# A change to a kernel

A Trainium2 kernel in raw Bass. Each change is traced through the code before it is run; then its result is given, and at the end why.

## The inputs

From the reference program:

~~~python
kernel_name = 'mk_flamingo_gated_d4_seqx_r8_6bf2c6'
~~~

The reference program's inputs, by name, type and shape:

~~~text
x: float32 [128, 64, 128]
ctx_1024: float32 [128, 64, 128]
mask_Bx1xSxS2_if1: int32 [128, 1, 64, 64]
mask_BxS2_ik0: int32 [128, 64]
mask_Bx1xSxS2_ik1: int32 [128, 1, 64, 64]
g_xattn: float32 [4]
g_ffn: float32 [4]
L0_xattn_Wq: float32 [128, 128]
L0_xattn_Wk: float32 [128, 128]
L0_xattn_Wv: float32 [128, 128]
L0_xattn_Wo: float32 [128, 128]
L0_xattn_bo: float32 [128]
L0_ffn_expert_embeddings: float32 [8, 128]
L0_ffn_first_linear: float32 [8, 256, 128]
L0_ffn_second_linear: float32 [8, 128, 256]
L1_xattn_Wq: float32 [128, 128]
L1_xattn_Wk: float32 [128, 128]
L1_xattn_Wv: float32 [128, 128]
L1_xattn_Wo: float32 [128, 128]
L1_ffn_gate_w: float32 [128, 16]
L1_ffn_gate_b: float32 [16]
L1_ffn_shared_wg: float32 [128, 64]
L1_ffn_shared_wu: float32 [128, 64]
L1_ffn_shared_wd: float32 [64, 128]
L1_ffn_experts_wg: float32 [16, 128, 64]
L1_ffn_experts_wu: float32 [16, 128, 64]
L1_ffn_experts_wd: float32 [16, 64, 128]
L2_xattn_Wq: float32 [128, 128]
L2_xattn_bq: float32 [128]
L2_xattn_Wk: float32 [128, 128]
L2_xattn_bk: float32 [128]
L2_xattn_Wv: float32 [128, 128]
L2_xattn_bv: float32 [128]
L2_xattn_Wo: float32 [128, 128]
L2_xattn_bo: float32 [128]
L2_ffn_gate_w: float32 [8, 128]
L2_ffn_gate_bias: float32 [8]
L2_ffn_w1: float32 [8, 256, 128]
L2_ffn_w2: float32 [8, 128, 256]
L2_ffn_w3: float32 [8, 256, 128]
L2_ffn_sw1: float32 [256, 128]
L2_ffn_sw2: float32 [128, 256]
L2_ffn_sw3: float32 [256, 128]
L3_xattn_Wv: float32 [128, 128]
L3_xattn_bv: float32 [128]
L3_xattn_Wk: float32 [128, 128]
L3_xattn_bk: float32 [128]
L3_xattn_Wq: float32 [128, 128]
L3_xattn_bq: float32 [128]
L3_xattn_Wo: float32 [128, 128]
L3_xattn_bo: float32 [128]
L3_ffn_Wr: float32 [128, 16]
L3_ffn_br: float32 [16]
L3_ffn_W1: float32 [16, 128, 128]
L3_ffn_b1: float32 [16, 128]
L3_ffn_g1: float32 [16, 128]
L3_ffn_be1: float32 [16, 128]
L3_ffn_W2: float32 [16, 128, 128]
L3_ffn_b2: float32 [16, 128]
~~~

## The kernel

This version passes the check below. Parts that the changes do not touch are left out, as marked.

~~~python
from contextlib import ExitStack
import concourse.bass as bass
from concourse import mybir
F32, F16, BF16 = mybir.dt.float32, mybir.dt.float16, mybir.dt.bfloat16
I32, U32 = mybir.dt.int32, mybir.dt.uint32
ALU, ACT, AX = mybir.AluOpType, mybir.ActivationFunctionType, mybir.AxisListType
LAYERS, D, HEADS, HD, SEQ, BATCH = 4, 128, 16, 8, 64, 128
TOK = BATCH * SEQ
TILE = 128
NT = 4
BLK = NT * TILE
NB = TOK // BLK
EXPERTS = [8, 16, 8, 16]
CAPACITY = -(-TOK // EXPERTS[0])
EPS = 1e-5
MASKED = -1e20
WS = 64.0
SCORE_SCALE = [HD ** -0.5, HD ** -0.5, HD ** -0.5, D ** -0.5]
MOE_COLS = [4096, 3328, 6912, 4096]
MOE_BASE = [sum(MOE_COLS[:i]) for i in range(LAYERS)]
W_AT = [0, MOE_COLS[2], 0, MOE_COLS[2]]
W_COLS = MOE_COLS[2] + MOE_COLS[3]
PIECES = [4, 4, 6, 4]
UNITS = [16, 9, 18, 16]
ROUTE_STEPS = [20, 14, 17, 20]
HW_POOL = [0, 8, 16, 0]
LATE = [1, 1, 1, 2]
# ... lines 28 to 37 left out
RING = [ring_plan(layer) for layer in range(LAYERS)]
RING_ACT = [sum(r) for r in RING]
RING_DVE = [len(r) - sum(r) - 1 for r in RING]
RING_OF = [
# ... lines 42 to 44 left out
     if u < 16 else [40 + 2 * (u - 16), 41 + 2 * (u - 16)] for u in range(18)],
    [[15 + 2 * u if u else 16, min(18 + 2 * u, 47)] for u in range(16)],
]
def turn(mix, attend, prepare, split=None):
    steps = []
    if mix:
        layer, b = mix
        n = UNITS[layer] + LATE[layer] + 1
        names = [("m_start", 0)]
        if layer == 3:
            names += [("m_pre", e) for e in range(EXPERTS[3] + 2)] + [("m_mid", 0)]
        names += [("m_unit", u) for u in range(n)]
        for i, (name, k) in enumerate(names):
            steps.append((0.001 + 0.95 * i / len(names), name, layer, b, k))
        steps.append((0.985, "m_end", layer, b, 0))
    if attend:
        layer, b = attend
        for t in range(NT):
            steps.append((0.0 + 0.06 * t, "q_scores", layer, b, t))
            steps.append((0.24, "q_exp", layer, b, t))
            at = 0.30 + 0.115 * t
            steps.append((at, "q_turn_a", layer, b, t))
            steps.append((at + 0.025, "q_turn_b", layer, b, t))
            steps.append((at + 0.05, "q_pv", layer, b, t))
            steps.append((at + 0.085, "q_oturn", layer, b, t))
            steps.append((at + 0.11, "q_out", layer, b, t))
        steps.append((0.80, "f_norm", layer, b, 0))
        steps.append((0.84, "f_turn", layer, b, 0))
        steps.append((0.87, "f_route", layer, b, 0))
        steps.append((0.96, "f_wturn", layer, b, 0))
    if prepare:
        layer, b = prepare
        steps.append((0.26, "p_load", layer, b, 0))
        steps.append((0.31, "p_norm", layer, b, 0))
        steps.append((0.37, "p_turn", layer, b, 0))
        steps.append((0.41, "p_q", layer, b, 0))
        steps.append((0.45, "p_k", layer, b, 0))
        steps.append((0.79, "p_v", layer, b, 0))
    if split is not None:
        for i in range(PIECES[split]):
            steps.append((0.2 + 0.1 * i, "w_split", split, 0, i))
    steps.sort(key=lambda s: s[0])
    return [s[1:] for s in steps]
def walk(eng, steps, enter):
    def run(sequence):
        for name, layer, b, k in sequence:
            if name in steps:
                steps[name](layer, b, k)
    run([("w_split", 0, 0, i) for i in range(PIECES[0])])
    run(turn(None, None, (0, 0)))
    run(turn(None, (0, 0), (0, 1)))
    for layer in range(LAYERS):
        enter(layer)
        run(turn((layer, 0), (layer, 1), (layer, 2)))
        with eng.Fori(1, NB - 2) as i:
            run(turn((layer, i), (layer, i + 1), (layer, i + 2)))
        last = layer == LAYERS - 1
        run(turn((layer, NB - 2), (layer, NB - 1), None if last else (layer + 1, 0),
                 None if last else layer + 1))
        run(turn((layer, NB - 1), None if last else (layer + 1, 0), None if last else (layer + 1, 1)))
class Signal:
    def __init__(self, sem, per_block):
        self.sem = sem
        self.n = per_block if isinstance(per_block, list) else [per_block] * LAYERS
        self.base = [NB * sum(self.n[:i]) for i in range(LAYERS)]
    def count(self, layer, b, k):
        return b * self.n[layer] + (self.base[layer] + k)
def build(nc, x_in, ctx_in, m0_in, m2_in, m3_in, watt_in, wmoe_in, wrt_in, rows_in, cols_in, bc_in,
          b1_in, b2_in, cst_in, out):
    scratch_q = nc.dram_tensor("scratch_q", (4, 128, BLK), F16).ap()
    scratch_k = nc.dram_tensor("scratch_k", (4, 128, BLK), F16).ap()
    with ExitStack() as ctx:
        def sb(name, shape, dt=F32):
            return ctx.enter_context(nc.sbuf_tensor(name, shape, dt))
        def sem(name):
            return ctx.enter_context(nc.semaphore(name))
# ... lines 121 to 129 left out
        bc = sb("bc", [128, LAYERS * D + 8 + 8])
# ... lines 131 to 180 left out
        r_lg = sb("r_lg", [128, NT, 16])
        r_ex = sb("r_ex", [128, NT, 16])
        r_val = sb("r_val", [128, NT, 16])
        r_key = sb("r_key", [128, NT, 16])
        r_oh = sb("r_oh", [128, 2, NT, 16])
        r_w = sb("r_w", [128, NT, 16])
        r_w2 = sb("r_w2", [128, NT, 16])
        r_rest = sb("r_rest", [128, 2, NT, 16])
        r_top = sb("r_top", [128, NT, 8])
        r_idx = sb("r_idx", [128, NT, 8], U32)
        r_idf = sb("r_idf", [128, NT, 8])
        r_s = sb("r_s", [128, 4, NT])
        r_one = sb("r_one", [128, NT, 8], BF16)
        r_sum = sb("r_sum", [128, 8])
        carry = sb("carry", [128, 8], BF16)
# ... lines 196 to 208 left out
        rsT = sb("rsT", [80, BLK], BF16)
        ps = [ctx.enter_context(nc.psum_tensor(f"ps{i}", [128, 512], F32)) for i in range(8)]
        S, A, T, R, Y = ps[0:2], ps[2], ps[3], ps[4:7], ps[7]
        in_x = [sem("x_loaded_0"), sem("x_loaded_1"), sem("x_loaded_rest")]
        in_c = sem("constants_loaded")
        in_w = sem("expert_weights_loaded")
        w_hi_ok, w_lo_ok, w_cen = sem("w_hi_ready"), sem("w_lo_ready"), sem("w_centred")
# ... lines 216 to 234 left out
        f_xn, f_xT, f_xTs, f_lg = signal("f_normed"), signal("f_turned"), signal("f_xT_saved"), signal("logits_ready")
        rt = signal("route_step", ROUTE_STEPS)
        rt_act = signal("route_act", 1)
# ... lines 238 to 250 left out
        def wait(eng, sig, layer, b, k, apart=False):
            value = sig.count(layer, b, k)
            if not (isinstance(value, int) and value <= 0):
                if apart and not isinstance(value, int):
                    value = eng.to_reg(value)
                    eng.wait_ge(c_dve, 1)
                eng.wait_ge(sig.sem, value)
        def tile_x(b, t, n=1):
            return xs[:, bass.ds((b * NT + t) * D, n * D)]
        def cast_row(ap, n):
            return ap.unsqueeze(2).to_broadcast([ap.shape[0], ap.shape[1], n])
        def wcol(hi, layer, at, n, rows_=128):
# ... lines 263 to 267 left out
        def ring_free(eng, layer, b, k, apart=False):
# ... lines 269 to 285 left out
        def lo_part(eng, layer, b, u):
            m = 64 if layer == 1 and u == 8 else 128
            weighted(eng, layer, b, u)
            wait(eng, hi_ok, layer, b, u + 1)
            wait(eng, y_ok, layer, b, max(u - 1, 0))
            eng.tensor_tensor(h_lo[0:m, u % 2, :], hw[0:m, u % 2, :], h_hi[0:m, u % 2, :], ALU.subtract)\
               .then_inc(lo_ok.sem, 1)
        block = ctx.enter_context(nc.Block())
        @block.sync
        def _(sp):
            def load_x(n, b0, b1_):
                sp.dma_start(xs[:, b0 * NT * D:b1_ * NT * D].rearrange("p (t d) -> p t d", d=D),
                             x_in[b0 * BLK:b1_ * BLK, :].rearrange("(t p) d -> p t d", p=128)).then_inc(in_x[n], 16)
# ... lines 299 to 301 left out
            sp.dma_start(cols[:, :], cols_in).then_inc(in_c, 16)
            sp.dma_start(bc[:, :], bc_in[0, :].partition_broadcast(128)).then_inc(in_c, 16)
            sp.dma_start(rows[:, :], rows_in).then_inc(in_c, 16)
            sp.dma_start(w_rt[:, :], wrt_in).then_inc(in_c, 16)
            sp.dma_start(b1[:, :], b1_in).then_inc(in_c, 16)
            sp.dma_start(b2[:, :], b2_in).then_inc(in_c, 16)
            load_x(1, 1, 2)
            def w_split(layer, b, k):
                if k == 0:
                    if layer:
                        sp.wait_ge(w_lo_ok, sum(PIECES[:layer]))
                        sp.wait_ge(w_hi_ok, sum(PIECES[:layer]))
                    sp.dma_start(staging[:, 0:MOE_COLS[layer]],
                                 wmoe_in[:, MOE_BASE[layer]:MOE_BASE[layer] + MOE_COLS[layer]]).then_inc(in_w, 16)
            def p_load(layer, b, k):
                wait(sp, p_vp, layer, b, 0, apart=True)
                wait(sp, p_kp, layer, b, 0, apart=True)
                sp.dma_start(ctxT[:, :], ctx_in[:, bass.ds(b * BLK, BLK)]).then_inc(ctx_ok.sem, 16)
                if layer == 1:
                    return
                wait(sp, mask_ok, layer, b, 0, apart=True)
                if layer == 2:
                    for half in range(2):
                        sp.dma_start(m_raw[64 * half:64 * half + 64, :, :].rearrange("p (o t) k -> p o (t k)", o=1),
                                     m2_in[bass.ds(b, 1), half, :].partition_broadcast(64))\
                            .then_inc(mask_in.sem, 16)
                else:
                    src = m0_in if layer == 0 else m3_in
                    sp.dma_start(m_raw[:, :, :], src[bass.ds(b * BLK, BLK), :].rearrange("(t p) k -> p t k", p=128))\
                        .then_inc(mask_in.sem, 16)
# ... lines 332 to 342 left out
            def p_k(layer, b, k):
# ... lines 344 to 350 left out
                wait(sp, k_ok, layer, b, 64, apart=True)
            def m_end(layer, b, k):
                if layer == LAYERS - 1:
                    wait(sp, x_mix, layer, b, 1, apart=True)
                    sp.dma_start(out[bass.ds(b * BLK, BLK), :].rearrange("(t p) d -> p t d", p=128),
                                 tile_x(b, 0, NT).rearrange("p (t d) -> p t d", d=D)).then_inc(stored, 16)
            def enter(layer):
                if layer == 0:
                    load_x(2, 2, NB)
            walk(sp, dict(w_split=w_split, p_load=p_load, p_q=p_q, p_k=p_k, m_end=m_end), enter)
            sp.wait_ge(stored, 16 * NB)
        @block.tensor
        def _(pe):
# ... lines 364 to 369 left out
            def enter(layer):
                pe.wait_ge(w_hi_ok, sum(PIECES[:layer + 1]))
                pe.wait_ge(w_lo_ok, sum(PIECES[:layer + 1]))
# ... lines 373 to 416 left out
            def q_turn(layer, b, t, half):
                if half == 0:
                    wait(pe, e_ok, layer, b, t + 1)
                    if t == 0:
                        wait(pe, wt_sv, layer, b, 0)
                    else:
                        wait(pe, ot_sv, layer, b, t)
                else:
                    wait(pe, pt_a, layer, b, t + 1)
                for i in range(4):
                    j = 4 * half + i
                    last = mm(T[:, i * 128:i * 128 + 128], prob[:, t, j * 128:j * 128 + 128], ident,
                              is_transpose=True, start=True, stop=True)
                last.then_inc(pt_ok.sem, 1)
# ... lines 431 to 446 left out
            def q_out(layer, b, t):
# ... lines 448 to 452 left out
                last.then_inc(out_ok.sem, 1)
            def f_turn(layer, b, k):
                wait(pe, f_xn, layer, b, 1)
                wait(pe, x_att, layer, b, 4)
                for t in range(NT):
                    last = mm(A[:, t * 128:t * 128 + 128], xn_f[:, t, :], ident, is_transpose=True, start=True, stop=True)
                last.then_inc(f_xT.sem, 1)
            def f_route(layer, b, k):
                E = EXPERTS[layer]
                at = (0, 8, 24, 32)[layer]
                row = {1: 384, 3: 400}.get(layer)
                wait(pe, f_xTs, layer, b, 1)
                wait(pe, ot_sv, layer, b, 4)
                for t in range(NT):
                    last = mm(T[:, t * E:t * E + E], xnT_f[:, t * 128:t * 128 + 128], w_rt[:, at:at + E],
                              start=True, stop=row is None)
                    if row is not None:
                        last = mm(T[:, t * E:t * E + E], ones_row[:, :], rows[:, row:row + E], start=False, stop=True)
                last.then_inc(f_lg.sem, 1)
                if layer == 0:
                    wait(pe, rt, 0, b, 13)
                    for t in range(NT):
                        o = A[:, 8 * t:8 * t + 8]
                        mm(o, tri[:, :], r_one[:, t, :], start=True, stop=False)
                        for s in range(t):
                            mm(o, ones_bf[:, :], r_one[:, s, :], start=False, stop=False)
                        last = mm(o, ones_bf[:, :], carry[:, :], start=False, stop=True)
                    last.then_inc(cum_ok.sem, 1)
            def f_wturn(layer, b, k):
                n = 3 * EXPERTS[layer]
                wait(pe, w3_ok, layer, b, 1, apart=True)
# ... lines 484 to 487 left out
            def m_start(layer, b, k):
                wait(pe, m_xl, layer, b, 1)
                wait(pe, m_wc, layer, b, 1)
# ... lines 491 to 579 left out
                last.then_inc(filled.sem, 1)
            walk(pe, dict(p_turn=p_turn, p_q=p_q, p_k=p_k, p_v=p_v, q_scores=q_scores,
                          q_turn_a=lambda l, b, t: q_turn(l, b, t, 0), q_turn_b=lambda l, b, t: q_turn(l, b, t, 1),
                          q_pv=q_pv, q_oturn=q_oturn, q_out=q_out, f_turn=f_turn, f_route=f_route, f_wturn=f_wturn,
                          m_start=m_start, m_unit=m_unit, m_pre=m_pre, m_mid=m_mid, m_end=m_end), enter)
        @block.scalar
        def _(sc):
            act_ = nc.scalar.activation
            sc.wait_ge(in_c, 128)
            act_(gate[:, :], bc[:, 520:528], ACT.Tanh).then_inc(c_act, 1)
            def enter(layer):
                if layer == 0:
                    sc.wait_ge(c_dve, 6)
            def w_split(layer, b, k):
                n = MOE_COLS[layer] // PIECES[layer]
                sc.wait_ge(in_w, 16 * (layer + 1))
                w_free(sc, layer)
                if layer == 3:
                    sc.wait_ge(w_cen, 2)
                act_(wcol(1, layer, k * n, n), staging[:, k * n:k * n + n], ACT.Copy, scale=WS).then_inc(w_hi_ok, 1)
# ... lines 600 to 615 left out
            def q_turn_b(layer, b, t):
                wait(sc, pt_ok, layer, b, 2 * t + 2)
                act_(probT[:, t % 2, 4:8, :].rearrange("p j n -> p (j n)"), T[:, :], ACT.Copy).then_inc(pt_b.sem, 1)
            def q_oturn(layer, b, t):
                wait(sc, ot_ok, layer, b, t + 1)
                wait(sc, out_ok, layer, b, t)
                act_(attT[:, :], T[:, 0:128], ACT.Copy).then_inc(ot_sv.sem, 1)
            def f_turn(layer, b, k):
                wait(sc, f_xT, layer, b, 1)
                wait(sc, m_xh, layer, b, 0)
                wait(sc, m_xl, layer, b, 0)
                act_(xnT_f[:, :], A[:, :], ACT.Copy).then_inc(f_xTs.sem, 1)
            def f_route(layer, b, k):
                E = EXPERTS[layer]
                if layer == 1:
                    wait(sc, f_lg, layer, b, 1)
                    wait(sc, rt, layer, b, 0)
                    act_(r_lg[:, :, 0:E], T[:, 0:NT * E].rearrange("p (t e) -> p t e", e=E), ACT.Tanh, scale=0.5)\
                        .then_inc(rt_act.sem, 1)
                else:
                    wait(sc, rt, layer, b, 3)
                    act_(r_ex[:, :, 0:E], r_ex[:, :, 0:E], ACT.Exp).then_inc(rt_act.sem, 1)
            def f_wturn(layer, b, k):
                n = 3 * EXPERTS[layer]
# ... lines 640 to 642 left out
            def m_start(layer, b, k):
                wait(sc, f_xTs, layer, b, 1)
                wait(sc, filled, layer, b, 0)
                wait(sc, y_ok, layer, b, 0)
                act_(x_hi[:, :], xnT_f[:, :], ACT.Copy).then_inc(m_xh.sem, 1)
# ... lines 648 to 681 left out
            def m_mid(layer, b, k):
# ... lines 683 to 685 left out
                act_(act[0:16, 0, :], Y[0:16, :], ACT.Sqrt, bias=eps_col[0:16, :]).then_inc(sd_ok.sem, 1)
            def m_end(layer, b, k):
                wait(sc, y_ok, layer, b, UNITS[layer])
                wait(sc, filled, layer, b, 0)
                act_(yT[:, :], Y[:, :], ACT.Copy).then_inc(yT_ok.sem, 1)
            walk(sc, dict(w_split=w_split, p_turn=p_turn, p_q=p_q, p_k=p_k, q_exp=q_exp, q_turn_b=q_turn_b,
                          q_oturn=q_oturn, f_turn=f_turn, f_route=f_route, f_wturn=f_wturn, m_start=m_start,
                          m_unit=m_unit, m_pre=m_pre, m_mid=m_mid, m_end=m_end), enter)
        @block.vector
        def _(ve):
# ... lines 696 to 731 left out
            ve.wait_ge(c_dve, 6)
            def enter(layer):
                if layer == 0:
                    ve.wait_ge(in_x[2], 16)
            def w_split(layer, b, k):
                n = MOE_COLS[layer] // PIECES[layer]
                if k == 0 and layer == 3:
                    ve.wait_ge(in_w, 16 * (layer + 1))
                    w1 = staging[:, 0:2048].rearrange("p (e h) -> p e h", h=D)
                    v.tensor_reduce(w_mean[:, :], w1, AX.X, ALU.add).then_inc(w_cen, 1)
                    ve.wait_ge(w_cen, 1)
                    v.scalar_tensor_tensor(out=w1, in0=cast_row(w_mean[:, :], D), scalar=-1.0 / D, in1=w1,
                                           op0=ALU.mult, op1=ALU.add).then_inc(w_cen, 1)
                ve.wait_ge(w_hi_ok, sum(PIECES[:layer]) + k + 1)
                w_free(ve, layer)
                v.scalar_tensor_tensor(out=wcol(0, layer, k * n, n), in0=staging[:, k * n:k * n + n], scalar=WS,
                                       in1=wcol(1, layer, k * n, n), op0=ALU.mult, op1=ALU.subtract).then_inc(w_lo_ok, 1)
            def moments(layer, b, st, mv, stat, mom, var):
                wait(ve, mom, layer, b, 0, apart=True)
                for t in range(NT):
                    last = v.bn_stats(st[:, t, :], tile_x(b, t))
                last.then_inc(stat.sem, 1)
                wait(ve, stat, layer, b, 1, apart=True)
                wait(ve, var, layer, b, 0, apart=True)
                for t in range(NT):
                    last = v.bn_aggr(mv[:, t, :], st[:, t, :])
                last.then_inc(mom.sem, 1)
            def normed(layer, b, xn, mv, r, rstd, done, turned):
                wait(ve, rstd, layer, b, 1)
                wait(ve, turned, layer, b, 0)
                for t in range(NT):
                    last = v.tensor_scalar(xn[:, t, :], tile_x(b, t), mv[:, t, 0:1], r[:, t:t + 1],
                                           ALU.subtract, ALU.mult)
                last.then_inc(done.sem, 1)
            def p_load(layer, b, k):
                if layer == 3:
                    wait(ve, mask_in, layer, b, 16)
                    wait(ve, s_mul, layer, b, 0)
                    v.tensor_scalar(m_mul[:, :, :], m_raw[:, :, :], 0.0, None, ALU.not_equal).then_inc(mask_ok.sem, 1)
            def p_norm(layer, b, k):
                if layer:
                    wait(ve, x_mix, layer - 1, b, 1, apart=True)
                elif isinstance(b, int):
                    ve.wait_ge(in_x[b], 16)
                wait(ve, p_xn, layer, b, 0, apart=True)
                moments(layer, b, p_st, p_mv, p_stat, p_mom, p_var)
                normed(layer, b, xn_a, p_mv, p_rs, p_rstd, p_xn, p_xT)
            def split(layer, b, bank, hl, col, hi, lo, in_dram):
                wait(ve, hi, layer, b, 1)
                wait(ve, in_dram, layer, b, 0)
                v.scalar_tensor_tensor(out=hl[:, 1, :], in0=bank[:, :], scalar=cols[:, col:col + 1], in1=hl[:, 0, :],
                                       op0=ALU.add, op1=ALU.subtract).then_inc(lo.sem, 1)
            def p_q(layer, b, k):
                split(layer, b, S[1], q_hl, 2 * layer, p_qh, p_ql, q_scr)
            def p_k(layer, b, k):
                split(layer, b, S[0], k_hl, 2 * layer + 1, p_kh, p_kl, k_scr)
            def p_v(layer, b, k):
# ... lines 789 to 826 left out
            def q_pv(layer, b, t):
# ... lines 828 to 840 left out
                last.then_inc(o_ok.sem, 1)
            def q_out(layer, b, t):
                wait(ve, out_ok, layer, b, t + 1)
                x = tile_x(b, t)
                v.scalar_tensor_tensor(out=x, in0=A[:, 0:128], scalar=gate[:, layer:layer + 1], in1=x,
                                       op0=ALU.mult, op1=ALU.add).then_inc(x_att.sem, 1)
            def f_norm(layer, b, k):
                wait(ve, x_att, layer, b, 4, apart=True)
                wait(ve, f_xn, layer, b, 0, apart=True)
                moments(layer, b, f_st, f_mv, f_stat, f_mom, f_var)
                normed(layer, b, xn_f, f_mv, f_rs, f_rstd, f_xn, f_xT)
            def f_route(layer, b, k):
                E = EXPERTS[layer]
                step = [0]
                def then(ins, wait_apart=False):
                    step[0] += 1
                    ins.then_inc(rt.sem, 1)
                    wait(ve, rt, layer, b, step[0], wait_apart)
                lg, ex, val, key = r_lg[:, :, 0:E], r_ex[:, :, 0:E], r_val[:, :, 0:E], r_key[:, :, 0:E]
                oh, w, w2 = r_oh[:, :, :, 0:E], r_w[:, :, 0:E], r_w2[:, :, 0:E]
                wait(ve, f_lg, layer, b, 1)
                if layer == 1:
                    wait(ve, rt_act, layer, b, 1, apart=layer == 0)
                    then(v.tensor_scalar(val, lg, 0.5, 0.5, ALU.mult, ALU.add), True)
                    key = val
                else:
                    then(v.tensor_copy(lg, T[:, 0:NT * E].rearrange("p (t e) -> p t e", e=E)))
                    then(v.tensor_reduce(r_s[:, 0, :], lg, AX.X, ALU.max))
                    then(v.tensor_tensor(ex, lg, cast_row(r_s[:, 0, :], E), ALU.subtract), True)
                    wait(ve, rt_act, layer, b, 1, apart=layer == 0)
                    if layer == 0:
                        val, key = ex, lg
                    else:
                        then(v.tensor_reduce(r_s[:, 1, :], ex, AX.X, ALU.add))
                        then(v.reciprocal(r_s[:, 2, :], r_s[:, 1, :]))
                        then(v.tensor_tensor(val, ex, cast_row(r_s[:, 2, :], E), ALU.mult), True)
                        if layer == 2:
                            gb = bc[:, 512:520].unsqueeze(1).to_broadcast([128, NT, E])
                            then(v.tensor_tensor(key, val, gb, ALU.add), True)
                        else:
                            key = val
                for t in range(NT):
                    last = v.max(r_top[:, t, :], key[:, t, :])
                then(last, True)
                for t in range(NT):
                    last = v.max_index(r_idx[:, t, :], r_top[:, t, :], key[:, t, :])
                then(last)
                then(v.tensor_copy(r_idf[:, :, :], r_idx[:, :, :]))
                iota = cst[:, 344:344 + E].unsqueeze(1).to_broadcast([128, NT, E])
                v.tensor_tensor(oh[:, 0], iota, cast_row(r_idf[:, :, 0], E), ALU.is_equal)
                then(v.tensor_tensor(oh[:, 1], iota, cast_row(r_idf[:, :, 1], E), ALU.is_equal))
                then(v.tensor_tensor(w, oh[:, 0], oh[:, 1], ALU.add))
                then(v.tensor_tensor(w2, w, val, ALU.mult))
                if layer != 2:
                    then(v.tensor_reduce(r_s[:, 3, :], w2, AX.X, ALU.add))
                    if layer == 3:
                        then(v.tensor_scalar(r_s[:, 3, :], r_s[:, 3, :], 1e-9, None, ALU.max))
                    then(v.reciprocal(r_s[:, 1, :], r_s[:, 3, :]))
                    then(v.tensor_tensor(w, w2, cast_row(r_s[:, 1, :], E), ALU.mult))
                    w, w2 = w2, w
                if layer == 0:
                    then(v.tensor_scalar(r_one[:, :, :], w2, 0.0, None, ALU.is_gt))
                    then(v.tensor_reduce(r_sum[:, :], r_one[:, :, :].rearrange("p t e -> p e t"), AX.X, ALU.add))
                    wait(ve, cum_ok, layer, b, 1)
                    then(v.scalar_tensor_tensor(out=w, in0=A[:, 0:NT * E].rearrange("p (t e) -> p t e", e=E),
                                                scalar=float(CAPACITY), in1=w2, op0=ALU.is_le, op1=ALU.mult))
                    then(v.tensor_tensor(carry[:, :], carry[:, :], r_sum[:, :], ALU.add))
                    w, w2 = w2, w
                parts = w3[:, :, 0:3 * E].rearrange("p t (k e) -> p t k e", k=3)
                rest = r_rest[:, :, :, 0:E]
                wait(ve, wt_ok, layer, b, 0)
                then(v.tensor_copy(parts[:, :, 0, :], w2))
                then(v.tensor_tensor(rest[:, 0], w2, parts[:, :, 0, :], ALU.subtract))
                then(v.tensor_copy(parts[:, :, 1, :], rest[:, 0]))
                then(v.tensor_tensor(rest[:, 1], rest[:, 0], parts[:, :, 1, :], ALU.subtract))
                v.tensor_copy(parts[:, :, 2, :], rest[:, 1]).then_inc(w3_ok.sem, 1)
                assert step[0] == ROUTE_STEPS[layer]
            def m_start(layer, b, k):
                wait(ve, m_xh, layer, b, 1)
                wait(ve, filled, layer, b, 0)
                wait(ve, y_ok, layer, b, 0)
                v.tensor_tensor(x_lo[:, :], xnT_f[:, :], x_hi[:, :], ALU.subtract).then_inc(m_xl.sem, 1)
            def hw_free(layer, b, u):
                wait(ve, hi_ok, layer, b, max(u - 1, 0))
                wait(ve, lo_ok, layer, b, max(u - 1, 0))
            def m_unit(layer, b, u):
# ... lines 927 to 966 left out
            def m_mid(layer, b, k):
# ... lines 968 to 978 left out
                for n, step in enumerate(steps_):
                    step().then_inc(rs_ok.sem, 1)
                    if n != 4:
                        wait(ve, rs_ok, layer, b, n + 1)
            def m_end(layer, b, k):
                n = len(RING[layer]) - 1
                wait(ve, filled, layer, b, n + 1)
                x = tile_x(b, 0, NT)
                v.scalar_tensor_tensor(out=x, in0=R[n % 3][:, :], scalar=gate_ffn[:, layer:layer + 1], in1=x,
                                       op0=ALU.mult, op1=ALU.add).then_inc(x_mix.sem, 1)
            walk(ve, dict(w_split=w_split, p_load=p_load, p_norm=p_norm, p_q=p_q, p_k=p_k, p_v=p_v, q_scores=q_scores,
                          q_turn_a=q_turn_a, q_pv=q_pv, q_out=q_out, f_norm=f_norm, f_route=f_route, m_start=m_start,
                          m_unit=m_unit, m_mid=m_mid, m_end=m_end), enter)
        @block.gpsimd
        def _(gp):
            g = nc.gpsimd
            g.memset(k_diag[:, :, :, :], 0.0).then_inc(c_pool, 1)
            g.memset(v_diag[:, :, :, :, :, :], 0.0).then_inc(c_pool, 1)
            gp.wait_ge(c_pool, 2)
            for h in range(2):
                last = g.memset(v_diag[64 * h:64 * h + 64, :, :, :, h, HD:HD + 1], 1.0)
            last.then_inc(c_pool, 1)
            gp.wait_ge(c_pool, 3)
            gp.wait_ge(c_dve, 1)
            def rstd(layer, b, mv, ve_, r, mom, var, out_, normed):
                wait(gp, mom, layer, b, 1, apart=True)
                wait(gp, out_, layer, b, 0, apart=True)
                g.tensor_scalar(ve_[:, :], mv[:, :, 1], EPS, None, ALU.add).then_inc(var.sem, 1)
                wait(gp, var, layer, b, 1)
                wait(gp, normed, layer, b, 0)
                g.tensor_tensor(r[:, :], ve_[:, :], neg_half[:, :], ALU.pow).then_inc(out_.sem, 1)
            def p_load(layer, b, k):
                if layer in (0, 2):
                    wait(gp, mask_in, layer, b, 16 if layer == 0 else 32, apart=True)
                    wait(gp, s_ok, layer, b, 0, apart=True)
                    g.tensor_scalar(m_add[:, :, :], m_raw[:, :, :], 0.0, MASKED, ALU.is_equal, ALU.mult)\
                        .then_inc(mask_ok.sem, 1)
            def p_norm(layer, b, k):
                rstd(layer, b, p_mv, p_ve, p_rs, p_mom, p_var, p_rstd, p_xn)
            def f_norm(layer, b, k):
                rstd(layer, b, f_mv, f_ve, f_rs, f_mom, f_var, f_rstd, f_xn)
            def m_start(layer, b, k):
                n = 3 * EXPERTS[layer]
                wait(gp, wt_sv, layer, b, 1, apart=True)
                wait(gp, filled, layer, b, 0, apart=True)
                wait(gp, y_ok, layer, b, 0, apart=True)
                g.tensor_copy(wT[0:n, :], wT_next[0:n, :]).then_inc(m_wc.sem, 1)
            def m_pre(layer, b, e):
                if e < 16:
                    wait(gp, read_act, layer, b, e + 1)
                    if e < 2:
                        wait(gp, hi_ok, layer, b, 0)
                        wait(gp, lo_ok, layer, b, 0)
                    else:
                        wait(gp, var_ok, layer, b, e - 1)
                    g.tensor_tensor(hw[:, e % 2, :], hidden[:, e, :], hidden[:, e, :], ALU.mult).then_inc(sq_ok.sem, 1)
            def m_unit(layer, b, u):
                if layer in (1, 2) and u < HW_POOL[layer]:
                    e = u // 2 if layer == 2 else u
                    wait(gp, read_dve, layer, b, u + 1)
                    wait(gp, hi_ok, layer, b, max(u - 1, 0))
                    wait(gp, lo_ok, layer, b, max(u - 1, 0))
                    g.tensor_tensor(hw[:, u % 2, :], had[:, u % 2, :], w_bc[:, e % 2, :], ALU.mult).then_inc(hw_pool.sem, 1)
                u -= LATE[layer]
                if layer in (0, 3) and 0 <= u < UNITS[layer]:
                    lo_part(g, layer, b, u)
            walk(gp, dict(p_load=p_load, p_norm=p_norm, f_norm=f_norm, m_start=m_start, m_pre=m_pre, m_unit=m_unit),
                 lambda layer: None)
def kernel(**inputs):
    import numpy as np
# ... lines 1049 to 1074 left out
    bc = np.concatenate([none, none, a["L2_xattn_bv"], a["L3_xattn_bv"], a["L2_ffn_gate_bias"], a["g_xattn"], a["g_ffn"]])[None]
    causal = np.tile(np.where(np.tril(np.ones((SEQ, SEQ), bool)), 0.0, MASKED), (2, 1))
    row = np.arange(128)[:, None]
    cst = np.concatenate([np.eye(128), np.triu(np.ones((128, 128))), causal, row % 8 == np.arange(8)[None],
                          row % 16 == np.arange(16)[None], np.tile(np.arange(16), (128, 1)), row % 32 == np.arange(16)[None]], axis=1).astype(f)
# ... lines 1080 to 1088 left out
    args = [nc.dram_tensor(k, x.shape, mybir.dt.from_np(x.dtype), kind="ExternalInput").ap() for k, x in arrays.items()]
    out = nc.dram_tensor("out_dram", (TOK, D), F32, kind="ExternalOutput").ap()
# ... lines 1091 to 1094 left out
~~~

## The check

Each version is built for the chip and then run in the instruction-level simulator with its race detector on. The run must end, and the outputs must be finite and agree with the reference within bounds. A version can fail by a data race, a semaphore race, a deadlock, NaN or inf, wrong values, a read of memory that it has not written, or a refusal by the build. The simulator fills memory that was never written with NaN and refuses most reads of bytes that still belong to an earlier tile. The race detector takes semaphore waits and drains, with what follows from them, as order. Queue order serves between TensorE's matmuls and transposes, except in the row-tile case below; on another engine it does not order a compute instruction's write after an earlier compute instruction's read, whatever the distance. It also counts as data races, when nothing orders them, two engines on one PSUM bank and 32-partition quadrant, reads included; two matmuls from different row tiles of one tiling mode into one bank and quadrant; and two Pool instructions in which different Q7 cores both read or both write the same 16 partitions, the cores being counted from each operand's start partition. A wait on an engine's compute instruction covers its earlier compute instructions. Most reads of SBUF or PSUM bytes last written under another tensor's name are refused, padding included.

## Change 1, to the kernel above

~~~diff
--- before.py
+++ after.py
@@ -45,63 +45,75 @@
      if u < 16 else [40 + 2 * (u - 16), 41 + 2 * (u - 16)] for u in range(18)],
     [[15 + 2 * u if u else 16, min(18 + 2 * u, 47)] for u in range(16)],
 ]
-def turn(mix, attend, prepare, split=None):
+def turn(mix, route, attend, prepare, split=None):
     steps = []
+    def step(at, name, where, k=0):
+        steps.append((at, name, *where, k))
     if mix:
-        layer, b = mix
-        n = UNITS[layer] + LATE[layer] + 1
+        layer = mix[0]
         names = [("m_start", 0)]
         if layer == 3:
             names += [("m_pre", e) for e in range(EXPERTS[3] + 2)] + [("m_mid", 0)]
-        names += [("m_unit", u) for u in range(n)]
+        names += [("m_unit", u) for u in range(UNITS[layer] + LATE[layer] + 1)]
         for i, (name, k) in enumerate(names):
-            steps.append((0.001 + 0.95 * i / len(names), name, layer, b, k))
-        steps.append((0.985, "m_end", layer, b, 0))
+            step(0.001 + 0.95 * i / len(names), name, mix, k)
+        step(0.985, "m_end", mix)
+    if route:
+        step(0.000, "f_stats", route)
+        step(0.040, "f_norm", route)
+        step(0.080, "f_turn", route)
+        step(0.120, "f_logits", route)
+        step(0.200, "f_exp", route)
+        step(0.225, "f_pick", route)
+        step(0.260, "f_count", route)
+        step(0.290, "f_parts", route)
+        step(0.330, "f_wturn", route)
     if attend:
-        layer, b = attend
         for t in range(NT):
-            steps.append((0.0 + 0.06 * t, "q_scores", layer, b, t))
-            steps.append((0.24, "q_exp", layer, b, t))
-            at = 0.30 + 0.115 * t
-            steps.append((at, "q_turn_a", layer, b, t))
-            steps.append((at + 0.025, "q_turn_b", layer, b, t))
-            steps.append((at + 0.05, "q_pv", layer, b, t))
-            steps.append((at + 0.085, "q_oturn", layer, b, t))
-            steps.append((at + 0.11, "q_out", layer, b, t))
-        steps.append((0.80, "f_norm", layer, b, 0))
-        steps.append((0.84, "f_turn", layer, b, 0))
-        steps.append((0.87, "f_route", layer, b, 0))
-        steps.append((0.96, "f_wturn", layer, b, 0))
+            step(0.001 + 0.05 * t, "q_scores", attend, t)
+            step(0.205, "q_exp", attend, t)
+            at = Q_FROM + Q_EACH * t
+            step(at, "q_turn_a", attend, t)
+            step(at + 0.20 * Q_EACH, "q_turn_b", attend, t)
+            step(at + 0.40 * Q_EACH, "q_pv", attend, t)
+            step(at + 0.65 * Q_EACH, "q_oturn", attend, t)
+            step(at + 0.85 * Q_EACH, "q_out", attend, t)
     if prepare:
-        layer, b = prepare
-        steps.append((0.26, "p_load", layer, b, 0))
-        steps.append((0.31, "p_norm", layer, b, 0))
-        steps.append((0.37, "p_turn", layer, b, 0))
-        steps.append((0.41, "p_q", layer, b, 0))
-        steps.append((0.45, "p_k", layer, b, 0))
-        steps.append((0.79, "p_v", layer, b, 0))
+        step(0.02, "p_load", prepare)
+        step(0.205, "p_mask", prepare)
+        step(0.22, "p_stats", prepare)
+        step(0.27, "p_norm", prepare)
+        step(0.31, "p_turn", prepare)
+        step(0.38, "p_q", prepare)
+        step(0.45, "p_k", prepare)
+        step(0.93, "p_v", prepare)
     if split is not None:
         for i in range(PIECES[split]):
-            steps.append((0.2 + 0.1 * i, "w_split", split, 0, i))
+            step(0.2 + 0.1 * i, "w_split", (split, 0), i)
     steps.sort(key=lambda s: s[0])
     return [s[1:] for s in steps]
+Q_FROM, Q_EACH = 0.34, 0.155
 def walk(eng, steps, enter):
     def run(sequence):
         for name, layer, b, k in sequence:
             if name in steps:
                 steps[name](layer, b, k)
     run([("w_split", 0, 0, i) for i in range(PIECES[0])])
-    run(turn(None, None, (0, 0)))
-    run(turn(None, (0, 0), (0, 1)))
+    run(turn(None, None, None, (0, 0)))
+    run(turn(None, None, (0, 0), (0, 1)))
+    run(turn(None, (0, 0), (0, 1), (0, 2)))
     for layer in range(LAYERS):
+        def at(b):
+            if b < NB:
+                return layer, b
+            return (layer + 1, b - NB) if layer + 1 < LAYERS else None
         enter(layer)
-        run(turn((layer, 0), (layer, 1), (layer, 2)))
-        with eng.Fori(1, NB - 2) as i:
-            run(turn((layer, i), (layer, i + 1), (layer, i + 2)))
-        last = layer == LAYERS - 1
-        run(turn((layer, NB - 2), (layer, NB - 1), None if last else (layer + 1, 0),
-                 None if last else layer + 1))
-        run(turn((layer, NB - 1), None if last else (layer + 1, 0), None if last else (layer + 1, 1)))
+        run(turn((layer, 0), (layer, 1), (layer, 2), (layer, 3)))
+        with eng.Fori(1, NB - 3) as i:
+            run(turn((layer, i), (layer, i + 1), (layer, i + 2), (layer, i + 3)))
+        for b in range(NB - 3, NB):
+            run(turn(at(b), at(b + 1), at(b + 2), at(b + 3),
+                     layer + 1 if b == NB - 3 and layer + 1 < LAYERS else None))
 class Signal:
     def __init__(self, sem, per_block):
         self.sem = sem
@@ -209,7 +221,7 @@
         rsT = sb("rsT", [80, BLK], BF16)
         ps = [ctx.enter_context(nc.psum_tensor(f"ps{i}", [128, 512], F32)) for i in range(8)]
         S, A, T, R, Y = ps[0:2], ps[2], ps[3], ps[4:7], ps[7]
-        in_x = [sem("x_loaded_0"), sem("x_loaded_1"), sem("x_loaded_rest")]
+        in_x = [sem("x_loaded_0"), sem("x_loaded_1"), sem("x_loaded_2"), sem("x_loaded_rest")]
         in_c = sem("constants_loaded")
         in_w = sem("expert_weights_loaded")
         w_hi_ok, w_lo_ok, w_cen = sem("w_hi_ready"), sem("w_lo_ready"), sem("w_centred")
@@ -306,6 +318,7 @@
             sp.dma_start(b1[:, :], b1_in).then_inc(in_c, 16)
             sp.dma_start(b2[:, :], b2_in).then_inc(in_c, 16)
             load_x(1, 1, 2)
+            load_x(2, 2, 3)
             def w_split(layer, b, k):
                 if k == 0:
                     if layer:
@@ -356,7 +369,7 @@
                                  tile_x(b, 0, NT).rearrange("p (t d) -> p t d", d=D)).then_inc(stored, 16)
             def enter(layer):
                 if layer == 0:
-                    load_x(2, 2, NB)
+                    load_x(3, 3, NB)
             walk(sp, dict(w_split=w_split, p_load=p_load, p_q=p_q, p_k=p_k, m_end=m_end), enter)
             sp.wait_ge(stored, 16 * NB)
         @block.tensor
@@ -457,7 +470,7 @@
                 for t in range(NT):
                     last = mm(A[:, t * 128:t * 128 + 128], xn_f[:, t, :], ident, is_transpose=True, start=True, stop=True)
                 last.then_inc(f_xT.sem, 1)
-            def f_route(layer, b, k):
+            def f_logits(layer, b, k):
                 E = EXPERTS[layer]
                 at = (0, 8, 24, 32)[layer]
                 row = {1: 384, 3: 400}.get(layer)
@@ -469,6 +482,7 @@
                     if row is not None:
                         last = mm(T[:, t * E:t * E + E], ones_row[:, :], rows[:, row:row + E], start=False, stop=True)
                 last.then_inc(f_lg.sem, 1)
+            def f_count(layer, b, k):
                 if layer == 0:
                     wait(pe, rt, 0, b, 13)
                     for t in range(NT):
@@ -580,7 +594,7 @@
                 last.then_inc(filled.sem, 1)
             walk(pe, dict(p_turn=p_turn, p_q=p_q, p_k=p_k, p_v=p_v, q_scores=q_scores,
                           q_turn_a=lambda l, b, t: q_turn(l, b, t, 0), q_turn_b=lambda l, b, t: q_turn(l, b, t, 1),
-                          q_pv=q_pv, q_oturn=q_oturn, q_out=q_out, f_turn=f_turn, f_route=f_route, f_wturn=f_wturn,
+                          q_pv=q_pv, q_oturn=q_oturn, q_out=q_out, f_turn=f_turn, f_logits=f_logits, f_count=f_count, f_wturn=f_wturn,
                           m_start=m_start, m_unit=m_unit, m_pre=m_pre, m_mid=m_mid, m_end=m_end), enter)
         @block.scalar
         def _(sc):
@@ -625,7 +639,7 @@
                 wait(sc, m_xh, layer, b, 0)
                 wait(sc, m_xl, layer, b, 0)
                 act_(xnT_f[:, :], A[:, :], ACT.Copy).then_inc(f_xTs.sem, 1)
-            def f_route(layer, b, k):
+            def f_exp(layer, b, k):
                 E = EXPERTS[layer]
                 if layer == 1:
                     wait(sc, f_lg, layer, b, 1)
@@ -689,7 +703,7 @@
                 wait(sc, filled, layer, b, 0)
                 act_(yT[:, :], Y[:, :], ACT.Copy).then_inc(yT_ok.sem, 1)
             walk(sc, dict(w_split=w_split, p_turn=p_turn, p_q=p_q, p_k=p_k, q_exp=q_exp, q_turn_b=q_turn_b,
-                          q_oturn=q_oturn, f_turn=f_turn, f_route=f_route, f_wturn=f_wturn, m_start=m_start,
+                          q_oturn=q_oturn, f_turn=f_turn, f_exp=f_exp, f_wturn=f_wturn, m_start=m_start,
                           m_unit=m_unit, m_pre=m_pre, m_mid=m_mid, m_end=m_end), enter)
         @block.vector
         def _(ve):
@@ -732,7 +746,7 @@
             ve.wait_ge(c_dve, 6)
             def enter(layer):
                 if layer == 0:
-                    ve.wait_ge(in_x[2], 16)
+                    ve.wait_ge(in_x[3], 16)
             def w_split(layer, b, k):
                 n = MOE_COLS[layer] // PIECES[layer]
                 if k == 0 and layer == 3:
@@ -763,18 +777,19 @@
                     last = v.tensor_scalar(xn[:, t, :], tile_x(b, t), mv[:, t, 0:1], r[:, t:t + 1],
                                            ALU.subtract, ALU.mult)
                 last.then_inc(done.sem, 1)
-            def p_load(layer, b, k):
+            def p_mask(layer, b, k):
                 if layer == 3:
                     wait(ve, mask_in, layer, b, 16)
                     wait(ve, s_mul, layer, b, 0)
                     v.tensor_scalar(m_mul[:, :, :], m_raw[:, :, :], 0.0, None, ALU.not_equal).then_inc(mask_ok.sem, 1)
-            def p_norm(layer, b, k):
+            def p_stats(layer, b, k):
                 if layer:
                     wait(ve, x_mix, layer - 1, b, 1, apart=True)
                 elif isinstance(b, int):
-                    ve.wait_ge(in_x[b], 16)
+                    ve.wait_ge(in_x[min(b, 3)], 16)
                 wait(ve, p_xn, layer, b, 0, apart=True)
                 moments(layer, b, p_st, p_mv, p_stat, p_mom, p_var)
+            def p_norm(layer, b, k):
                 normed(layer, b, xn_a, p_mv, p_rs, p_rstd, p_xn, p_xT)
             def split(layer, b, bank, hl, col, hi, lo, in_dram):
                 wait(ve, hi, layer, b, 1)
@@ -844,75 +859,83 @@
                 x = tile_x(b, t)
                 v.scalar_tensor_tensor(out=x, in0=A[:, 0:128], scalar=gate[:, layer:layer + 1], in1=x,
                                        op0=ALU.mult, op1=ALU.add).then_inc(x_att.sem, 1)
-            def f_norm(layer, b, k):
+            def f_stats(layer, b, k):
                 wait(ve, x_att, layer, b, 4, apart=True)
                 wait(ve, f_xn, layer, b, 0, apart=True)
                 moments(layer, b, f_st, f_mv, f_stat, f_mom, f_var)
+            def f_norm(layer, b, k):
                 normed(layer, b, xn_f, f_mv, f_rs, f_rstd, f_xn, f_xT)
-            def f_route(layer, b, k):
+            step = [0]
+            def then(ins, layer, b, wait_apart=False):
+                step[0] += 1
+                ins.then_inc(rt.sem, 1)
+                wait(ve, rt, layer, b, step[0], wait_apart)
+            def f_logits(layer, b, k):
                 E = EXPERTS[layer]
-                step = [0]
-                def then(ins, wait_apart=False):
-                    step[0] += 1
-                    ins.then_inc(rt.sem, 1)
-                    wait(ve, rt, layer, b, step[0], wait_apart)
-                lg, ex, val, key = r_lg[:, :, 0:E], r_ex[:, :, 0:E], r_val[:, :, 0:E], r_key[:, :, 0:E]
+                lg, ex = r_lg[:, :, 0:E], r_ex[:, :, 0:E]
+                step[0] = 0
+                if layer != 1:
+                    wait(ve, f_lg, layer, b, 1)
+                    then(v.tensor_copy(lg, T[:, 0:NT * E].rearrange("p (t e) -> p t e", e=E)), layer, b)
+                    then(v.tensor_reduce(r_s[:, 0, :], lg, AX.X, ALU.max), layer, b)
+                    then(v.tensor_tensor(ex, lg, cast_row(r_s[:, 0, :], E), ALU.subtract), layer, b)
+            def f_pick(layer, b, k):
+                E = EXPERTS[layer]
+                lg, ex, val = r_lg[:, :, 0:E], r_ex[:, :, 0:E], r_val[:, :, 0:E]
                 oh, w, w2 = r_oh[:, :, :, 0:E], r_w[:, :, 0:E], r_w2[:, :, 0:E]
-                wait(ve, f_lg, layer, b, 1)
-                if layer == 1:
-                    wait(ve, rt_act, layer, b, 1, apart=layer == 0)
-                    then(v.tensor_scalar(val, lg, 0.5, 0.5, ALU.mult, ALU.add), True)
+                wait(ve, rt_act, layer, b, 1, apart=layer == 0)
+                if layer == 0:
+                    val, key = ex, lg
+                elif layer == 1:
+                    then(v.tensor_scalar(val, lg, 0.5, 0.5, ALU.mult, ALU.add), layer, b, True)
                     key = val
                 else:
-                    then(v.tensor_copy(lg, T[:, 0:NT * E].rearrange("p (t e) -> p t e", e=E)))
-                    then(v.tensor_reduce(r_s[:, 0, :], lg, AX.X, ALU.max))
-                    then(v.tensor_tensor(ex, lg, cast_row(r_s[:, 0, :], E), ALU.subtract), True)
-                    wait(ve, rt_act, layer, b, 1, apart=layer == 0)
-                    if layer == 0:
-                        val, key = ex, lg
-                    else:
-                        then(v.tensor_reduce(r_s[:, 1, :], ex, AX.X, ALU.add))
-                        then(v.reciprocal(r_s[:, 2, :], r_s[:, 1, :]))
-                        then(v.tensor_tensor(val, ex, cast_row(r_s[:, 2, :], E), ALU.mult), True)
-                        if layer == 2:
-                            gb = bc[:, 512:520].unsqueeze(1).to_broadcast([128, NT, E])
-                            then(v.tensor_tensor(key, val, gb, ALU.add), True)
-                        else:
-                            key = val
+                    then(v.tensor_reduce(r_s[:, 1, :], ex, AX.X, ALU.add), layer, b)
+                    then(v.reciprocal(r_s[:, 2, :], r_s[:, 1, :]), layer, b)
+                    then(v.tensor_tensor(val, ex, cast_row(r_s[:, 2, :], E), ALU.mult), layer, b, True)
+                    key = val
+                    if layer == 2:
+                        key = r_key[:, :, 0:E]
+                        gb = bc[:, 512:520].unsqueeze(1).to_broadcast([128, NT, E])
+                        then(v.tensor_tensor(key, val, gb, ALU.add), layer, b, True)
                 for t in range(NT):
                     last = v.max(r_top[:, t, :], key[:, t, :])
-                then(last, True)
+                then(last, layer, b, True)
                 for t in range(NT):
                     last = v.max_index(r_idx[:, t, :], r_top[:, t, :], key[:, t, :])
-                then(last)
-                then(v.tensor_copy(r_idf[:, :, :], r_idx[:, :, :]))
+                then(last, layer, b)
+                then(v.tensor_copy(r_idf[:, :, :], r_idx[:, :, :]), layer, b)
                 iota = cst[:, 344:344 + E].unsqueeze(1).to_broadcast([128, NT, E])
                 v.tensor_tensor(oh[:, 0], iota, cast_row(r_idf[:, :, 0], E), ALU.is_equal)
-                then(v.tensor_tensor(oh[:, 1], iota, cast_row(r_idf[:, :, 1], E), ALU.is_equal))
-                then(v.tensor_tensor(w, oh[:, 0], oh[:, 1], ALU.add))
-                then(v.tensor_tensor(w2, w, val, ALU.mult))
+                then(v.tensor_tensor(oh[:, 1], iota, cast_row(r_idf[:, :, 1], E), ALU.is_equal), layer, b)
+                then(v.tensor_tensor(w, oh[:, 0], oh[:, 1], ALU.add), layer, b)
+                then(v.tensor_tensor(w2, w, val, ALU.mult), layer, b)
                 if layer != 2:
-                    then(v.tensor_reduce(r_s[:, 3, :], w2, AX.X, ALU.add))
+                    then(v.tensor_reduce(r_s[:, 3, :], w2, AX.X, ALU.add), layer, b)
                     if layer == 3:
-                        then(v.tensor_scalar(r_s[:, 3, :], r_s[:, 3, :], 1e-9, None, ALU.max))
-                    then(v.reciprocal(r_s[:, 1, :], r_s[:, 3, :]))
-                    then(v.tensor_tensor(w, w2, cast_row(r_s[:, 1, :], E), ALU.mult))
-                    w, w2 = w2, w
+                        then(v.tensor_scalar(r_s[:, 3, :], r_s[:, 3, :], 1e-9, None, ALU.max), layer, b)
+                    then(v.reciprocal(r_s[:, 1, :], r_s[:, 3, :]), layer, b)
+                    then(v.tensor_tensor(w, w2, cast_row(r_s[:, 1, :], E), ALU.mult), layer, b)
                 if layer == 0:
-                    then(v.tensor_scalar(r_one[:, :, :], w2, 0.0, None, ALU.is_gt))
-                    then(v.tensor_reduce(r_sum[:, :], r_one[:, :, :].rearrange("p t e -> p e t"), AX.X, ALU.add))
+                    then(v.tensor_scalar(r_one[:, :, :], w, 0.0, None, ALU.is_gt), layer, b)
+                    then(v.tensor_reduce(r_sum[:, :], r_one[:, :, :].rearrange("p t e -> p e t"), AX.X, ALU.add), layer, b)
+            def f_parts(layer, b, k):
+                E = EXPERTS[layer]
+                w = r_w2[:, :, 0:E] if layer == 2 else r_w[:, :, 0:E]
+                if layer == 0:
+                    taken = r_w2[:, :, 0:E]
                     wait(ve, cum_ok, layer, b, 1)
-                    then(v.scalar_tensor_tensor(out=w, in0=A[:, 0:NT * E].rearrange("p (t e) -> p t e", e=E),
-                                                scalar=float(CAPACITY), in1=w2, op0=ALU.is_le, op1=ALU.mult))
-                    then(v.tensor_tensor(carry[:, :], carry[:, :], r_sum[:, :], ALU.add))
-                    w, w2 = w2, w
+                    then(v.scalar_tensor_tensor(out=taken, in0=A[:, 0:NT * E].rearrange("p (t e) -> p t e", e=E),
+                                                scalar=float(CAPACITY), in1=w, op0=ALU.is_le, op1=ALU.mult), layer, b)
+                    then(v.tensor_tensor(carry[:, :], carry[:, :], r_sum[:, :], ALU.add), layer, b)
+                    w = taken
                 parts = w3[:, :, 0:3 * E].rearrange("p t (k e) -> p t k e", k=3)
                 rest = r_rest[:, :, :, 0:E]
                 wait(ve, wt_ok, layer, b, 0)
-                then(v.tensor_copy(parts[:, :, 0, :], w2))
-                then(v.tensor_tensor(rest[:, 0], w2, parts[:, :, 0, :], ALU.subtract))
-                then(v.tensor_copy(parts[:, :, 1, :], rest[:, 0]))
-                then(v.tensor_tensor(rest[:, 1], rest[:, 0], parts[:, :, 1, :], ALU.subtract))
+                then(v.tensor_copy(parts[:, :, 0, :], w), layer, b)
+                then(v.tensor_tensor(rest[:, 0], w, parts[:, :, 0, :], ALU.subtract), layer, b)
+                then(v.tensor_copy(parts[:, :, 1, :], rest[:, 0]), layer, b)
+                then(v.tensor_tensor(rest[:, 1], rest[:, 0], parts[:, :, 1, :], ALU.subtract), layer, b)
                 v.tensor_copy(parts[:, :, 2, :], rest[:, 1]).then_inc(w3_ok.sem, 1)
                 assert step[0] == ROUTE_STEPS[layer]
             def m_start(layer, b, k):
@@ -986,8 +1009,9 @@
                 x = tile_x(b, 0, NT)
                 v.scalar_tensor_tensor(out=x, in0=R[n % 3][:, :], scalar=gate_ffn[:, layer:layer + 1], in1=x,
                                        op0=ALU.mult, op1=ALU.add).then_inc(x_mix.sem, 1)
-            walk(ve, dict(w_split=w_split, p_load=p_load, p_norm=p_norm, p_q=p_q, p_k=p_k, p_v=p_v, q_scores=q_scores,
-                          q_turn_a=q_turn_a, q_pv=q_pv, q_out=q_out, f_norm=f_norm, f_route=f_route, m_start=m_start,
+            walk(ve, dict(w_split=w_split, p_mask=p_mask, p_stats=p_stats, p_norm=p_norm, p_q=p_q, p_k=p_k, p_v=p_v,
+                          q_scores=q_scores, q_turn_a=q_turn_a, q_pv=q_pv, q_out=q_out, f_stats=f_stats, f_norm=f_norm,
+                          f_logits=f_logits, f_pick=f_pick, f_parts=f_parts, m_start=m_start,
                           m_unit=m_unit, m_mid=m_mid, m_end=m_end), enter)
         @block.gpsimd
         def _(gp):
@@ -1007,15 +1031,15 @@
                 wait(gp, var, layer, b, 1)
                 wait(gp, normed, layer, b, 0)
                 g.tensor_tensor(r[:, :], ve_[:, :], neg_half[:, :], ALU.pow).then_inc(out_.sem, 1)
-            def p_load(layer, b, k):
+            def p_mask(layer, b, k):
                 if layer in (0, 2):
                     wait(gp, mask_in, layer, b, 16 if layer == 0 else 32, apart=True)
                     wait(gp, s_ok, layer, b, 0, apart=True)
                     g.tensor_scalar(m_add[:, :, :], m_raw[:, :, :], 0.0, MASKED, ALU.is_equal, ALU.mult)\
                         .then_inc(mask_ok.sem, 1)
-            def p_norm(layer, b, k):
+            def p_stats(layer, b, k):
                 rstd(layer, b, p_mv, p_ve, p_rs, p_mom, p_var, p_rstd, p_xn)
-            def f_norm(layer, b, k):
+            def f_stats(layer, b, k):
                 rstd(layer, b, f_mv, f_ve, f_rs, f_mom, f_var, f_rstd, f_xn)
             def m_start(layer, b, k):
                 n = 3 * EXPERTS[layer]
@@ -1042,7 +1066,7 @@
                 u -= LATE[layer]
                 if layer in (0, 3) and 0 <= u < UNITS[layer]:
                     lo_part(g, layer, b, u)
-            walk(gp, dict(p_load=p_load, p_norm=p_norm, f_norm=f_norm, m_start=m_start, m_pre=m_pre, m_unit=m_unit),
+            walk(gp, dict(p_mask=p_mask, p_stats=p_stats, f_stats=f_stats, m_start=m_start, m_pre=m_pre, m_unit=m_unit),
                  lambda layer: None)
 def kernel(**inputs):
     import numpy as np
~~~

### Trace

**Step 1. The diff, hunk by hunk.**
- `turn` takes `route`.
- `walk` gains a third prologue turn. Its loop becomes `Fori(1, NB - 3)`, its tail runs three blocks, and `split` moves to `b == NB - 3`.
- `in_x` grows to four semaphores, with `load_x(2, 2, 3)`, `load_x(3, 3, NB)` and `ve.wait_ge(in_x[3], 16)`.
- PE f_route splits into f_logits (bank T) and f_count (bank A). Scalar f_route becomes f_exp.
- Vector: p_mask, p_stats, p_norm, f_stats, f_norm, f_logits, f_pick, f_parts. `then` and `step` are now shared.
- Pool: p_mask, p_stats and f_stats take the old bodies. The step dictionaries follow.

**Step 2. Block coverage.** TOK = 8192 and BLK = 512, so NB = 16. The prologue prepares 0; then attends 0 and prepares 1; then routes 0, attends 1, prepares 2. Layer 0's first turn is mix 0, route 1, attend 2, prepare 3. The loop runs i = 1..12: a middle trip i = 6 gives 6, 7, 8, 9 and the last gives 12, 13, 14, 15. The tail b = 13 gives mix 13, route 14, attend 15, prepare (1,0). b = 14 prepares (1,1), b = 15 prepares (1,2) with attend (1,1) and route (1,0). Layer 1 then starts with mix 0, route 1, attend 2, prepare 3. In layer 3 `at` returns None past 15. Each block is visited once per stage.

**Step 3. Input loads.** `in_x[min(b, 3)]` gives semaphores 0, 1, 2 in the prologue. Block 3 is prepared after `enter(0)`, where SP has issued blocks 3 to 15 and Vector waits `in_x[3] >= 16`. Blocks 4 and up are covered by that wait. Each semaphore has one DMA, so 16 means landed.

**Step 4. Does x cross a layer too early?** p_stats (1,0) waits `x_mix, layer - 1, b, 1`, met by mix (0,0). p_stats (1,2) runs with mix 15 and needs only mix 2. Route (1,0) reads x after `wait(ve, x_att, layer, b, 4, apart=True)`. That attend was in the turn before.

**Step 5. Route step counts.** Layer 0: f_logits 3; f_pick max 4, index 5, cast 6, one-hot 7, w 8, w2 9, reduce 10, reciprocal 11, w 12, r_one 13, r_sum 14; f_parts 15, 16, then four to 20. Layer 1: 1, then 2 to 10, then 14. Layer 2: 3, 7, 8 to 13, then 17. Layer 3: 3, 6, 7 to 16, then 20. All equal `[20, 14, 17, 20]`. PE's `wait(pe, rt, 0, b, 13)` still lands on r_one. `step[0] = 0` is set before the `if layer != 1`, so layer 1 also starts at zero.

**Step 6. Which buffer reaches f_parts?** Layer 2 leaves the masked values in r_w2 and f_parts takes r_w2. Layers 1 and 3 write the normalised values to r_w, and r_w is taken. Layer 0 reads r_w, writes `taken` in r_w2 and continues with it. The old swaps give the same tensors. r_key is bound only in layer 2, its only user.

**Step 7. Scalar against Vector in routing.** Layer 1's Vector dropped its f_lg wait, but `wait(ve, rt_act, layer, b, 1, ...)` covers it: Vector does not touch T there. Tanh overwrites r_lg after `wait(sc, rt, layer, b, 0)`, which at (1,0) is 16 * 20 = 320, past every layer 0 read. For the other layers exp waits step 3 at 0.200, after f_logits at 0.120, and f_pick follows at 0.225. No cycle.

**Step 8. Bank T, now that route b shares a turn with attend b+1.** f_logits at 0.12 waits `ot_sv, layer, b, 4`, the previous turn's last copy out of T. Can q_turn_a of b+1 overwrite T early? It waits `wt_sv` at (b+1, 0), which means f_wturn of b has been saved. That step is at 0.33 and q_turn_a(0) at 0.34, so the wait is reachable and orders the bank.

**Step 9. Bank A.** f_turn at 0.08 waits `x_att` at (b, 4). f_count at 0.26 follows PE's f_logits wait on f_xTs, so Scalar's read of A is over. Vector reads A in f_parts and PE's q_out(0) comes at 0.34 + 0.13175 = 0.472. The q_turn_a wait on wt_sv implies w3_ok, which follows that read. Carry is safe as well: Vector adds to it only after cum_ok.

**Step 10. xnT_f, xn_f, wT_next.** Scalar's f_turn(b) at 0.08 waits m_xh and m_xl at (b, 0). m_start(b-1) is at 0.001 in the same turn. PE's earlier logits read precedes the transpose that bumps f_xT, so PE completion covers it. xn_f is held by `turned`. The wait that protects wT_next is in the omitted f_wturn; m_start still precedes it.

**Step 11. Moments.** Pool's rstd for f runs at 0.000, before its m_start. It needs f_mom from Vector's f_stats, also 0.000, and Vector's wait for variance is at (b, 0). Normed at 0.04 waits rstd. The prepare pair at 0.22 and 0.27 has the same form. No wait points forward.

**Step 12. Masks.** p_load at 0.02 waits mask_ok at (b, 0), which the previous turn supplied. Pool's p_mask at 0.205 waits s_ok at (b, 0), the scores of attend b-1, whose last step is at 0.151. Layer 3's s_mul writer is omitted. The p_mask step stays after all q_scores and before q_turn_a, as its place was at 0.26.

**Step 13. Prepare against attend.** p_turn (0.31) now precedes q_turn_a(0) (0.34), and p_q (0.38) precedes q_pv(0) (0.402). p_v at 0.93 precedes q_out(3) at 0.937. The printed `split` reads S[1] for q and S[0] for k, apart from A and T. The bank of p_turn and p_v and their waits are omitted. If p_turn used A it could meet Vector's f_parts read, and if p_v waited for q_out(3) it would block; neither can be shown. q_pv(3) at 0.867 and q_oturn(3) at 0.906 still come before p_v.

**Step 14. Weight split.** It moves one turn earlier. Layer 2 reuses the columns of layer 0, whose mixes ended before layer 1. SP waits w_lo_ok and w_hi_ok before refilling staging, and PE's `enter` waits the full sums. w_free is omitted.

**Step 15. Forecast.** No printed line gives a cycle, an unordered access or a changed value. The riskiest new access is attend b+1 writing T and A in the same turn as route b. It is closed by `wait(pe, wt_sv, layer, b, 0)` in q_turn. What remains is the omitted prepare code, where a deadlock from p_v would rank ahead of a race on p_turn's bank. A pass is expected.

Verdict before the run: it passes the check (chance of passing: 73 in 100).

### Result

The version passed the check.

## Why change 1 passed

A near version deadlocked:

~~~text
DeadlockException: Deadlock detected!
simulate(): machine quiescent with 33 timeline(s) still parked — deadlock:
  core 0 I-1081: parked on SemWait { wait: SyncWait { sync_type: semaphore, id: 158, ant_name: Some("route_step"), wait_mode: sem_ge_imm, wait_value: Some(13), wait_reg: None }, receive_overhead_ns: 29 }
  core 0 I-117: parked on SemWait { wait: SyncWait { sync_type: semaphore, id: 126, ant_name: Some("q_lo"), wait_mode: sem_ge_imm, wait_value: Some(3), wait_reg: None }, receive_overhead_ns: 0 }
  core 0 I-13784: parked on SemWait { wait: SyncWait { sync_type: semaphore, id: 102, ant_name: Some("x_loaded_rest"), wait_mode: sem_ge_imm, wait_v
~~~

From that version to this one (the hunks that bear on the fault; 5 others are left out):

~~~diff
--- before.py
+++ after.py
@@ -221,5 +222,5 @@
         ps = [ctx.enter_context(nc.psum_tensor(f"ps{i}", [128, 512], F32)) for i in range(8)]
         S, A, T, R, Y = ps[0:2], ps[2], ps[3], ps[4:7], ps[7]
-        in_x = [sem("x_loaded_0"), sem("x_loaded_1"), sem("x_loaded_rest")]
+        in_x = [sem("x_loaded_0"), sem("x_loaded_1"), sem("x_loaded_2"), sem("x_loaded_rest")]
         in_c = sem("constants_loaded")
         in_w = sem("expert_weights_loaded")
@@ -318,4 +319,5 @@
             sp.dma_start(b2[:, :], b2_in).then_inc(in_c, 16)
             load_x(1, 1, 2)
+            load_x(2, 2, 3)
             def w_split(layer, b, k):
                 if k == 0:
@@ -368,5 +370,5 @@
             def enter(layer):
                 if layer == 0:
-                    load_x(2, 2, NB)
+                    load_x(3, 3, NB)
             walk(sp, dict(w_split=w_split, p_load=p_load, p_q=p_q, p_k=p_k, m_end=m_end), enter)
             sp.wait_ge(stored, 16 * NB)
@@ -745,5 +747,5 @@
             def enter(layer):
                 if layer == 0:
-                    ve.wait_ge(in_x[2], 16)
+                    ve.wait_ge(in_x[3], 16)
             def w_split(layer, b, k):
                 n = MOE_COLS[layer] // PIECES[layer]
@@ -785,5 +787,5 @@
                     wait(ve, x_mix, layer - 1, b, 1, apart=True)
                 elif isinstance(b, int):
-                    ve.wait_ge(in_x[min(b, 2)], 16)
+                    ve.wait_ge(in_x[min(b, 3)], 16)
                 wait(ve, p_xn, layer, b, 0, apart=True)
                 moments(layer, b, p_st, p_mv, p_stat, p_mom, p_var)
~~~

The third prologue turn is the easiest place to break. It prepares block (0, 2) before any `enter(0)`. In the near version `in_x[min(b, 2)]` makes Vector's p_stats wait on `x_loaded_rest`, whose only DMA, `load_x(2, 2, NB)`, SP issues in `enter`. SP must first finish its prologue steps. I-117 is parked on `q_lo` at 3, the third block's q split. Vector makes that split in p_q at 0.38, after p_stats at 0.22. SP therefore waits for Vector, and Vector (likely I-13784, on `x_loaded_rest`) waits for a load that SP has not issued. I-1081, on `route_step` at 13, is a consequence: f_pick at 0.225 stands behind the parked p_stats, so only the three steps of f_logits have been counted.

The passing version puts `load_x(2, 2, 3)` before SP's walk, on its own `x_loaded_2`. `in_x[min(b, 3)]` selects that semaphore for block 2, and `load_x(3, 3, NB)` with `ve.wait_ge(in_x[3], 16)` serves block 3 onward. The kernel before the change prepared only blocks 0 and 1 in its prologue, so loading from block 2 in `enter` was early enough. The deciding rule comes from the code: each engine runs its steps in order, so a load placed behind a wait cannot release that wait. The message shows the parked waits.

On a chip. No chip run of this version is shown, and a pass in the simulator leaves that open.

The trace in hindsight. The forecast was right. Steps 2 and 3 decided it: block 2 is prepared in the prologue on semaphore 2, and block 3 only after `enter(0)`. Step 3 did not say that `load_x(2, 2, 3)` precedes SP's walk and its q_lo wait, which is the point that matters. Recounted: 12 loop trips, route totals 20, 14, 17, 20, r_one at 13, 320 at layer 1's start, and 0.402, 0.867, 0.93 before 0.93675. The pass settles, in the simulator, the doubts of steps 10, 12, 13 and 14, which rested on left-out lines: the wT_next wait, the s_mul writer, the bank and waits of p_turn and p_v, and w_free.

To carry over. When a pipeline gains a stage and its prologue prepares one more block, check that the DMA for that block is issued ahead of every wait in the issuing engine's prologue that depends, directly or through other engines, on that DMA's data, and that the consumer waits on the semaphore that this DMA raises.
